# Four-layer network: rotary attention, gated attention, state-space scan, routed experts

A Trainium2 kernel in Tile, and a series of changes to it. Each change is traced through the code, then its result is given.

The kernel keeps 16 token tiles `xs` of [128, 256] in SBUF and adds each layer's result to them, with weights passing through the seven-slot `ring` pool. In the last layer `route`, `count` and `places` give each token two expert places among 47 slots of 128 rows, and `send()` scatters the `xna` rows into the DRAM tile `sent`, which was first filled with filler rows. The expert loop runs skewed: one trip loads rows for slot s + 3, calls `tokens(s)`, `up(s - 1)` and `back(s - 2)`, and `back` scatters 128 result rows into the DRAM tile `done`. `collect` then loads each token's two rows of `done`, weights them and stores the output. Tile derives the semaphores, except among the scatters put in the groups "sends" and "results", which are declared free of dependences on one another.

## The inputs

The reference program's inputs, by name, type and shape:

~~~text
L0_attn_x: float32 [2, 1024, 256]
L0_attn_Wq: float32 [256, 256]
L0_attn_Wk: float32 [256, 256]
L0_attn_Wv: float32 [256, 256]
L0_attn_Wo: float32 [256, 256]
L0_ffn_w_gate_up: float32 [2048, 256]
L0_ffn_w_down: float32 [256, 1024]
L1_attn_Wq: float32 [2048, 256]
L1_attn_Wk: float32 [512, 256]
L1_attn_Wv: float32 [512, 256]
L1_attn_Wo: float32 [256, 2048]
L1_attn_Wkc: float32 [32, 128]
L1_attn_Wgslc: float32 [16, 256]
L1_attn_Wgswa: float32 [16, 256]
L1_ffn_w_gate: float32 [1024, 256]
L1_ffn_w_up: float32 [1024, 256]
L1_ffn_w_down: float32 [256, 1024]
L2_attn_W_in: float32 [256, 4640]
L2_attn_b_in: float32 [4640]
L2_attn_conv_w: float32 [2560, 4]
L2_attn_conv_b: float32 [2560]
L2_attn_A_log: float32 [32]
L2_attn_D_param: float32 [32]
L2_attn_dt_bias: float32 [32]
L2_attn_norm_w: float32 [2048]
L2_attn_W_out: float32 [2048, 256]
L2_attn_b_out: float32 [256]
L2_attn_mup_vector: float32 [4640]
L2_ffn_w1: float32 [704, 256]
L2_ffn_w2: float32 [704, 256]
L2_ffn_w3: float32 [256, 704]
L3_attn_Ws: float32 [256, 32]
L3_attn_Wa: float32 [256, 32]
L3_attn_Wo: float32 [256, 256]
L3_attn_bo: float32 [256]
L3_ffn_router_w: float32 [256, 16]
L3_ffn_W1: float32 [16, 256, 512]
L3_ffn_W2: float32 [16, 512, 256]
~~~

## The kernel

This version passes the check below. Parts that the changes do not touch are left out, as marked.

~~~python
import math
from contextlib import ExitStack
import concourse.bass as bass
import concourse.tile as tile
from concourse import mybir
from concourse._compat import with_exitstack
F32, I32, U32 = mybir.dt.float32, mybir.dt.int32, mybir.dt.uint32
AF = mybir.ActivationFunctionType
ALU = mybir.AluOpType
AX = mybir.AxisListType
PSUM = bass.MemoryType.PSUM
P = 128
B, T, D = 2, 1024, 256
NT = B * T // P
NB = B * T // 512
TPB = 4
QT = T // P
NSLOT = 47
EPS = 1e-5
NEG = -1e30
C_ID, C_NEG, C_GT, C_LE, C_ONE, C_SEL = 0, 128, 256, 384, 512, 640
C_ROW, C_NONE = 776, 778
C_COLS = C_NONE + NSLOT
ROW = D + 2
@with_exitstack
def kernel_body(ctx: ExitStack, tc: tile.TileContext, a: dict, out: bass.AP):
    nc = tc.nc
    V, S, G, PE = nc.vector, nc.scalar, nc.gpsimd, nc.tensor
    keep = ctx.enter_context(tc.tile_pool(name="keep", bufs=1))
    ring = ctx.enter_context(tc.tile_pool(name="ring", bufs=7))
    dram = ctx.enter_context(tc.tile_pool(name="dram", bufs=1, space=bass.MemoryType.DRAM))
    def load(dst, src):
        nc.sync.dma_start(out=dst, in_=src)
    def slot(name):
        return ring.tile([P, 2048], F32, tag="w", name=name)
    def part(t, at, k, m):
        return t[:, at : at + k * m].rearrange("p (k m) -> p k m", k=k)
    def rows(src):
        return src.rearrange("(k p) m -> p k m", p=P)
    def kept(name, shape):
        return keep.tile(shape, F32, tag=name, name=name)
    cst = kept("cst", [P, C_COLS])
    load(cst, a["cst"])
    ident = cst[:, C_ID : C_ID + P]
    negmask = cst[:, C_NEG : C_NEG + P]
    gt = cst[:, C_GT : C_GT + P]
    le = cst[:, C_LE : C_LE + P]
    ones = cst[:, C_ONE : C_ONE + P]
    sel = cst[:, C_SEL : C_SEL + 135]
    xs = []
    xsrc = a["x"].rearrange("b (i p) d -> (b i) p d", p=P)
    for i in range(NT):
        xt = kept(f"x{i}", [P, D])
        nc.scalar.dma_start(out=xt, in_=xsrc[i])
        xs.append(xt)
    sent = dram.tile([NSLOT * P, ROW], F32, tag="sent", name="sent")
    done = dram.tile([2 * B * T + NSLOT * P, D], F32, tag="done", name="done")
    eps_t = kept("eps", [P, 1])
    V.memset(eps_t, EPS)
    def norm(pool, psum, layer, xn_bufs):
        xns, xnT = [], []
        for blk in range(NB):
            mv = pool.tile([P, TPB, 2], F32, tag="mv", name=f"mv{layer}_{blk}", bufs=2)
            for t in range(TPB):
                st = pool.tile([P, 6], F32, tag="st", name=f"st{layer}_{blk}_{t}", bufs=2)
                V.bn_stats(st, xs[blk * TPB + t])
                V.bn_aggr(mv[:, t, :], st)
            sd = pool.tile([P, TPB], F32, tag="sd", name=f"sd{layer}_{blk}", bufs=2)
            S.activation(sd, mv[:, :, 1], AF.Sqrt, bias=eps_t)
            rs = pool.tile([P, TPB], F32, tag="rs", name=f"rs{layer}_{blk}", bufs=2)
            V.reciprocal(rs, sd)
            for t in range(TPB):
                i = blk * TPB + t
                xn = pool.tile([P, D], F32, tag="xn", name=f"xn{layer}_{i}", bufs=xn_bufs)
                V.tensor_scalar(
                    xn, xs[i], mv[:, t, 0:1], rs[:, t : t + 1], op0=ALU.subtract, op1=ALU.mult
                )
                xns.append(xn)
            xt = keep.tile([P, 2, 512], F32, tag=f"xnT{blk}", name=f"xnT{layer}_{blk}")
            for k in range(2):
                pt = psum.tile([P, TPB, P], F32, tag="A", name=f"ln_ps{layer}_{blk}_{k}")
                for t in range(TPB):
                    PE.transpose(pt[:, t, :], xns[blk * TPB + t][:, k * P : (k + 1) * P], ident)
                S.copy(xt[:, k, :], pt.rearrange("p t q -> p (t q)"))
            xnT.append(xt)
        return xns, xnT
    def tok(xnT, i, k):
        return xnT[i // TPB][:, k, (i % TPB) * P : (i % TPB + 1) * P]
    def mm(out_, lhsT, rhs, first, last):
        PE.matmul(out_, lhsT=lhsT, rhs=rhs, start=first, stop=last)
    def add_to_x(i, ps):
        V.tensor_tensor(xs[i], ps, xs[i], ALU.add)
    def psum_pool(name):
        return tc.tile_pool(name=name, bufs=2, space=PSUM, reuse_waits="tile")
    def work_pool(name):
        return tc.tile_pool(name=name, bufs=2, reuse_waits="tile")
    turn = [0]
    def evacuate(dst, src):
        turn[0] += 1
        if turn[0] % 2:
            S.copy(dst, src)
        else:
            V.tensor_copy(dst, src)
    def softmax(pool, sc, n, pr, total, name):
        V.tensor_tensor(sc[:, n - P : n], sc[:, n - P : n], negmask, ALU.add)
        nmax = pool.tile([P, 1], F32, tag="nmax", name=f"nmax{name}", bufs=4)
        V.tensor_reduce(nmax, sc[:, :n], axis=AX.X, op=ALU.max, negate=True)
        S.activation(pr, sc[:, :n], AF.Exp, bias=nmax, accum_out=total)
    def ffn(pool, psum, xnT, layer, nh, gate_w, up_w, down_w, func):
        for blk in range(NB):
            hs = []
            for h, n in enumerate(nh):
                gp = psum.tile([P, 512], F32, tag="A", name=f"g{layer}_{blk}_{h}")
                up = psum.tile([P, 512], F32, tag="S", name=f"u{layer}_{blk}_{h}")
# ... lines 115 to 118 left out
                sg = pool.tile([P, 512], F32, tag="sg", name=f"sg{layer}_{blk}_{h}", bufs=3)
                S.activation(sg[:n], gp[:n], func)
                hT = pool.tile([P, 512], F32, tag="hT", name=f"hT{layer}_{blk}_{h}", bufs=12)
                V.tensor_tensor(hT[:n], up[:n], sg[:n], ALU.mult)
                hs.append(hT)
            for t in range(TPB):
                op = psum.tile([P, D], F32, tag="O", name=f"d{layer}_{blk}_{t}")
# ... lines 126 to 128 left out
    def load_swiglu(gu_src, down_src, layer):
        gu = [slot(f"gu{layer}_{k}") for k in range(2)]
        for k in range(2):
            load(gu[k], gu_src[k * P : (k + 1) * P, :])
        dn = part(slot(f"dn{layer}"), 0, 8, D)
        load(dn, rows(down_src))
        return gu, dn
    w0a, w0b = slot("w0a"), slot("w0b")
# ... lines 137 to 151 left out
    with work_pool("l0") as pool, tc.tile_pool(
        name="l0_ps", bufs=1, space=PSUM, reuse_waits="tile"
    ) as psum:
        tabs = pool.tile([P, 2, T], F32, tag="tabs", name="tabs0", bufs=1)
# ... lines 156 to 161 left out
        turned = [
            [dram.tile([2 * P, T], F32, tag=f"{what}{b}", name=f"{what}{b}") for what in ("qd", "kd")]
            for b in range(B)
        ]
        nms = [pool.tile([P, 4, 4, 32], F32, tag=f"nm{n}", name=f"nm0_{n}", bufs=1) for n in range(2)]
        for nm in nms:
            G.memset(nm, 0.0)
        acc = psum.tile([P, 2, 256], F32, tag="O", name="acc0")
        def banks(of, n_, name):
            return [of.tile([P, 512], F32, tag=f"{name}{n}", name=f"{name}{n}") for n in range(n_)]
        m0 = banks(psum, 1, "m0_")[0]
        free = [m0]
        def pe(out_, lhsT, rhs, first, last):
            tc.keep_in_program_order(PE.matmul(out_, lhsT=lhsT, rhs=rhs, start=first, stop=last))
        def pe_t(out_, in_):
            tc.keep_in_program_order(PE.transpose(out_, in_, ident))
        def bank():
            free.append(free.pop(0))
            return free[-1]
        def rotary(b, w_, c):
# ... lines 182 to 188 left out
            rot = pool.tile([P, 2, 256], F32, tag="rot", name=f"rot{w_}{b}_{c}", bufs=3)
            t2 = pool.tile([P, 2, 256], F32, tag="t2", name=f"t2{w_}{b}_{c}")
# ... lines 191 to 198 left out
        def fetch(b, g):
            both = []
            for w_ in range(2):
                t_ = pool.tile([P, T], F32, tag="qk", name=f"qk{b}_{g}_{w_}", bufs=8)
                G.memset(t_, float(w_))
                for j in range(4):
                    load(t_[32 * j + 1 : 32 * j + 17, :], turned[b][w_].rearrange("(r h) t -> h r t", h=16)[4 * g + j])
                both.append(t_)
            qk[b, g] = both
        def values(b, j):
# ... lines 209 to 212 left out
            for t in range(2):
                v = pool.tile([P, 16 * 17 + 15], F32, tag="v", name=f"v0_{b}_{2 * j + t}", bufs=10)
# ... lines 215 to 220 left out
        def maxima(mx, b, g, qt, c, w):
# ... lines 222 to 234 left out
            else:
                m2 = pool.tile([P, 4, 1], F32, tag="m2", name=f"m2{b}{g}{qt}{c}", bufs=4)
                V.tensor_reduce(m2, mx[:, :, :w], axis=AX.X, op=ALU.max, negate=True)
                V.tensor_tensor(dst, dst, m2, ALU.min)
        def take_off(mx, b, g, h):
            q = qk[b, g][0]
            for t in range(4):
                pe_t(mx[:, 0, t * P : (t + 1) * P], nms[g % 2][:, t].rearrange("p j r -> p (j r)"))
            cols = slice(h * 512, (h + 1) * 512)
            V.tensor_tensor(q[:, cols], mx[:, 0, :], q[:, cols], ALU.add)
        def scores(sc, b, pair, jp, qc, kb):
# ... lines 246 to 253 left out
            pT = pool.tile([P, 2, 2, 256], F32, tag="pT", name=f"pT{b}_{pair}_{jp}_{qc}_{kb}", bufs=3)
# ... lines 255 to 273 left out
        def keep_sums(b, pair, jp, qc, kb):
            if kb == 2 * qc + 1:
                if qc == 0:
                    os_[b, pair, jp] = pool.tile([P, T], F32, tag="o", name=f"oT{b}_{pair}_{jp}", bufs=4)
                S.copy(os_[b, pair, jp][:, 256 * qc : 256 * qc + 256], acc[:, qc % 2, :])
        def divide(b, pair, jp, h):
# ... lines 280 to 284 left out
            rc = pool.tile([P, 16], F32, tag="rc", name=f"rc0_{n_}")
            V.reciprocal(rc, ot.rearrange("p t (s r) -> p (t s) r", r=32)[:, :, 0])
            rx = pool.tile([P, 16, 32], F32, tag="t2", name=f"rx0_{n_}")
            G.tensor_copy(rx, rc.unsqueeze(2).to_broadcast([P, 16, 32]))
            def back():
                rp = bank()
                for t in range(4):
                    pe_t(rp[:, t * P : (t + 1) * P], rx[:, 4 * t : 4 * t + 4].rearrange("p s r -> p (s r)"))
                cols = slice(512 * h, 512 * h + 512)
                V.tensor_tensor(o[:, cols], o[:, cols], rp, ALU.mult)
            return back
        def project(b, pair, qt):
            i = b * QT + qt
            yp = bank()[:, :D]
            for jp in range(2):
                pe(yp, os_[b, pair, jp][:, qt * P : (qt + 1) * P], wo0[:, 2 * pair + jp, :], jp == 0, jp == 1)
            add_to_x(i, yp)
        hid = {}
        def hidden(blk, h):
# ... lines 304 to 309 left out
            th = pool.tile([P, 256], F32, tag="th", name=f"th{blk}_{h}")
            S.activation(th, ps[:, 0], AF.Tanh, scale=0.5)
            V.scalar_tensor_tensor(th, th, 1.0, ps[:, 0], op0=ALU.add, op1=ALU.mult)
            hT = pool.tile([P, 256], F32, tag="hT", name=f"hT{blk}_{h}", bufs=10)
            V.tensor_tensor(hT, ps[:, 1], th, ALU.mult)
            hid[blk, h] = hT
        def down(blk, t):
            op = bank()[:, :D]
            def some(h0):
                for h in range(h0, h0 + 4):
                    pe(op, hid[blk, h][:, t * P : (t + 1) * P], dn0[:, h, :], h == 0, h == 7)
                if h0 == 0:
                    return 1.7, lambda: some(4)
                add_to_x(2 * blk + t, op)
            return some(0)
# ... lines 325 to 365 left out
        LEAD, PER = 30, 40
        waiting = [None]
        def round_(n, mx, sc):
            m = n - LEAD
            if n % PER == LEAD + 1 and n // PER + 1 < len(pairs):
                b, pair = pairs[n // PER + 1]
                fetch(b, 2 * pair)
                fetch(b, 2 * pair + 1)
            if n == 32:
                soon.extend(
                    (1.7, lambda w_=w_, c=c: rotary(1, w_, c)) for c in range(0, T, 256) for w_ in range(2)
                )
            now = None
            if 0 <= m < len(second_pass):
                now = (*second_pass[m], scores(sc, *second_pass[m]))
# ... lines 381 to 385 left out
            if n < len(first_pass):
                b, g, qt, c, w = first_pass[n]
                if qt % 4 == 3 and c + w == (qt + 1) * P:
                    take_off(mx, b, g, qt // 4)
            if waiting[0]:
                b, pair, jp, qc, kb, _ = waiting[0]
                keep_sums(b, pair, jp, qc, kb)
                if kb == 2 * qc + 1 and qc % 2:
                    def division(b=b, pair=pair, jp=jp, h=qc // 2):
                        back = divide(b, pair, jp, h)
                        soon.insert(0, (0.45, back))
                    soon.append((1.2, division))
                    if jp == 1:
                        for qt in range(4 * (qc // 2), 4 * (qc // 2) + 4):
                            soon.append((0.85, lambda b=b, pair=pair, qt=qt: project(b, pair, qt)))
                if (b, pair, jp, qc) == (0, 1, 1, 3) and kb % 2:
                    soon.insert(0, (1.7, lambda j=kb // 2: values(1, j)))
            waiting[0] = now
        def phase(name):
            return tc.tile_pool(name=name, bufs=1, space=PSUM, reuse_waits="tile")
# ... lines 406 to 409 left out
        with phase("l0_max") as xp:
            mx = xp.tile([P, 4, 512], F32, tag="X", name="mx0")
            with phase("l0_lead") as some:
                free[1:] = banks(some, 2, "lead")
                for n in range(LEAD):
                    round_(n, mx, None)
                while begun:
                    fill(1.7)
                free[:] = [m0]
            with phase("l0_sc") as yp:
                sc = yp.tile([P, 2, 2, 256], F32, tag="Y", name="sc0")
# ... lines 421 to 430 left out
    w1k, w1v = part(w1kv, 0, 2, 512), part(w1kv, 1024, 2, 512)
    load(w1k, rows(a["L1_wk"]))
    load(w1v, rows(a["L1_wv"]))
    for k in range(2):
        load(w1o[k], rows(a["L1_wo"][k * 1024 : (k + 1) * 1024, :]))
    w1g = kept("w1g", [P, 2, 32])
    load(w1g, rows(a["L1_wg"]))
    with work_pool("l1n") as pool, psum_pool("l1n_ps") as psum:
        none = pool.tile([P, D], F32, tag="none", name="none", bufs=1)
        G.memset(none, 0.0)
        nowhere = pool.tile([P, NSLOT, 2], F32, tag="nowhere", name="nowhere", bufs=1)
        G.memset(nowhere, -P)
        G.tensor_copy(nowhere[:, :, 0], cst[:, C_NONE : C_NONE + NSLOT])
        slots = sent.rearrange("(s p) d -> p s d", p=P)
        nc.scalar.dma_start(out=slots[:, :, :D], in_=none.unsqueeze(1).to_broadcast([P, NSLOT, D]))
        nc.scalar.dma_start(out=slots[:, :, D:], in_=nowhere)
        V.tensor_scalar_mul(w1k, w1k, 1.0 / math.sqrt(128.0))
        _, xnT = norm(pool, psum, 1, 5)
    with work_pool("l1") as pool, tc.tile_pool(
        name="l1_ps", bufs=1, space=PSUM, reuse_waits="tile"
    ) as psum:
        tabs = pool.tile([P, 2, T], F32, tag="tabs", name="tabs1", bufs=1)
        load(tabs, a["L1_rope"])
        gu1, dn1 = load_swiglu(a["L1_gu"], a["L1_dn"], 1)
        def pe(out_, lhsT, rhs, first, last):
            tc.keep_in_program_order(PE.matmul(out_, lhsT=lhsT, rhs=rhs, start=first, stop=last))
        def pe_t(out_, in_):
            tc.keep_in_program_order(PE.transpose(out_, in_, ident))
        m1 = psum.tile([P, 512], F32, tag="M", name="m1")
        free = [m1]
        def bank():
            free.append(free.pop(0))
            return free[-1]
        gate = pool.tile([P, NT, 16], F32, tag="gate", name="gate1", bufs=1)
        def gates1():
# ... lines 466 to 469 left out
            sg = pool.tile([P, NT, 32], F32, tag="t2", name="sg1")
            S.activation(sg, gp, AF.Sigmoid)
            V.tensor_tensor(gate, sg[:, :, :16], sg[:, :, 16:], ALU.add)
        def rope(dst, ps, cols, name):
            V.tensor_tensor(dst, ps, tabs[:, 0, cols], ALU.mult)
            t2 = pool.tile([P, 512], F32, tag="t2", name=f"t2{name}")
            V.tensor_tensor(t2[0:64], ps[64:128], tabs[64:128, 1, cols], ALU.mult)
            V.tensor_tensor(t2[64:128], ps[0:64], tabs[0:64, 1, cols], ALU.mult)
            G.tensor_tensor(dst, dst, t2, ALU.add)
        groups = [(b, g) for b in range(B) for g in range(4)]
        kTs, qTs, vgs = {}, {}, {}
        def key(b, g, h):
            if (b, g) not in kTs:
                kTs[b, g] = pool.tile([P, T], F32, tag="k1", name=f"kT1_{b}_{g}")
# ... lines 484 to 488 left out
        def query(b, g, j, h):
            if (b, g, j) not in qTs:
                qTs[b, g, j] = pool.tile([P, T], F32, tag="q1", name=f"qT1_{b}_{g}_{j}", bufs=8)
# ... lines 492 to 497 left out
        def value(b, g, h):
            if (b, g) not in vgs:
                vgs[b, g] = pool.tile([P, QT, P], F32, tag="v1", name=f"v1_{b}_{g}")
# ... lines 501 to 505 left out
        def projections(b, g):
            return (
                [lambda h=h: key(b, g, h) for h in range(2)]
                + [lambda j=j, h=h: query(b, g, j, h) for j in range(4) for h in range(2)]
                + [lambda h=h: value(b, g, h) for h in range(2)]
            )
        def phase(name):
            return tc.tile_pool(name=name, bufs=1, space=PSUM, reuse_waits="tile")
        with phase("l1_open") as some:
            free[1:] = [some.tile([P, 512], F32, tag=f"o{n}", name=f"o1_{n}") for n in range(6)]
# ... lines 516 to 519 left out
        with phase("l1_main") as main:
            def scores(b, g, qt, j):
# ... lines 522 to 524 left out
                sc = main.tile([P, T], F32, tag="S", name=f"sc{nm}", bufs=2)
# ... lines 526 to 529 left out
                pr = pool.tile([P, 512 * (1 + long)], F32, tag=f"pr{long}", name=f"pr{nm}", bufs=7)
                total = pool.tile([P, 1], F32, tag="total", name=f"total{nm}", bufs=4)
                softmax(pool, sc, n, pr[:, :n], total, nm)
                r = pool.tile([P, 1], F32, tag="r", name=f"r{nm}", bufs=4)
# ... lines 534 to 539 left out
            def outputs(b, g, qt, prs):
                nm = f"1_{b}_{g}_{qt}"
                made = {}
                def turn(kb):
                    tp = main.tile([P, 4, P], F32, tag="T", name=f"tp{nm}_{kb}", bufs=2)
                    for j in range(4):
                        pe_t(tp[:, j, :], prs[j][:, kb * P : (kb + 1) * P])
                    made[kb] = pool.tile([P, 4, P], F32, tag="pT1", name=f"pT{nm}_{kb}", bufs=3)
                    with tc.high_priority():
                        (V.tensor_copy if kb % 2 else S.copy)(made[kb], tp)
                def product(kb):
                    if kb == 0:
                        made["op"] = main.tile([P, 4, P], F32, tag="O", name=f"op{nm}")
# ... lines 553 to 557 left out
                    if kb == qt:
                        oT = pool.tile([P, 4, P], F32, tag="oT1", name=f"oT{nm}")
# ... lines 560 to 562 left out
                def project(oT):
                    yp = bank()[:, :D]
                    for j in range(4):
                        h = 4 * g + j
                        pe(yp, oT[:, j, :], w1o[h // 8][:, h % 8, :], j == 0, j == 3)
                    add_to_x(b * QT + qt, yp)
# ... lines 569 to 647 left out
    with work_pool("l2") as pool, tc.tile_pool(
        name="l2_ps", bufs=2, space=PSUM, reuse_waits="tile"
    ) as psum:
# ... lines 651 to 665 left out
        def pe(out_, lhsT, rhs, first, last):
            tc.keep_in_program_order(PE.matmul(out_, lhsT=lhsT, rhs=rhs, start=first, stop=last))
        def pe_t(out_, in_):
            tc.keep_in_program_order(PE.transpose(out_, in_, ident))
        def act(*args, **kw):
            tc.keep_in_program_order(S.activation(*args, **kw))
        def small(tag, blk, shape=(P, 2, 32), bufs=1):
            return pool.tile(list(shape), F32, tag=tag, name=f"{tag}_{blk}", bufs=bufs)
        def bank(tag, shape, name):
            return psum.tile(shape, F32, tag=tag, name=name, bufs={"A": 3, "S": 3, "Y": 2}[tag])
        hist = pool.tile([P, 20, 3], F32, tag="hist", name="hist", bufs=1)
        state = pool.tile([P, 2, 4, 64], F32, tag="state", name="state", bufs=1)
        N2, PB = 8, 4
        quads, bcs, dts, gates = {}, {}, {}, {}
        def tokens(blk):
            c = 256 * (blk % 2)
            return xnT[blk // 2], slice(c, c + 256)
        def by_quad(v, q):
            return v.rearrange("p (a g n) -> p a g n", a=2, g=4)[:, :, q, :]
        def steps2(blk):
            xb, cols = tokens(blk)
            dp = bank("S", [P, 2, 32], f"dp_{blk}")
            for t in range(2):
                for k in range(2):
                    at = cols.start + t * P
                    pe(dp[:, t, :], xb[:, k, at : at + P], w2r[:, k, 512:544], k == 0, k == 1)
            def heads(row):
                return pd[:, row, :].unsqueeze(1).to_broadcast([P, 2, 32])
            u = small("u", blk)
# ... lines 695 to 721 left out
        def project(blk, f):
            xb, cols = tokens(blk)
            if f >= 16:
                if f == 16:
                    bcs[blk] = pool.tile([P, 4, 256], F32, tag="bc", name=f"bc_{blk}")
                dst = bcs[blk][:, f - 16 : f - 14, :]
            else:
                q, half = (f % 8) // 2, f // 8
                if half == 0:
                    quads[blk, q] = pool.tile([P, 4, 256], F32, tag="xx", name=f"xx_{blk}_{q}", bufs=11)
# ... lines 732 to 738 left out
            xp = pool.tile([P, 2, 259], F32, tag="xp", name=f"xp{blk}_{f}")
# ... lines 740 to 761 left out
        def silu(t_):
            tf = t_.rearrange("p f t -> p (f t)")
            act(tf, tf, AF.Silu)
        made = {}
        def prepare(blk, t, hs, fill, now):
# ... lines 767 to 773 left out
            def decay(q, a):
                g = q + 4 * a
                dm = pool.tile([P, 4, P], F32, tag="dm", name=f"dm{nm}_{g}")
# ... lines 777 to 782 left out
                ml = pool.tile([P, 4, P], F32, tag="ml", name=f"ml{nm}_{g}", bufs=6)
                act(ml, lp, AF.Exp)
                c["ml"][q, a] = ml
            def times_dt(q):
# ... lines 787 to 789 left out
                xd = pool.tile([P, 8, 64], F32, tag="xd", name=f"xd{nm}_{q}", bufs=3)
# ... lines 791 to 797 left out
            def from_start(a):
                dAx = pool.tile([P, 4, 4, 32], F32, tag="dAx", name=f"dAx{nm}_{a}")
# ... lines 800 to 804 left out
                cd = pool.tile([P, 4, P], F32, tag="cd", name=f"cd{nm}_{a}", bufs=3)
                act(cd, rp, AF.Exp)
                if a == 0:
                    c["carry"] = pool.tile([P, 2, 4], F32, tag="carry", name=f"carry{nm}")
# ... lines 809 to 813 left out
            def to_end():
                ep = bank("S", [P, 32], f"ep{nm}")
                pe(ep, gt, dAc, True, True)
                de = pool.tile([P, 32], F32, tag="de", name=f"de{nm}")
# ... lines 818 to 821 left out
                bt = pool.tile([P, 2, P], F32, tag="bt", name=f"bt{nm}")
# ... lines 823 to 856 left out
        def scan(blk, t, hs):
# ... lines 858 to 863 left out
            if not last:
                for q in qs:
                    xe = pool.tile([P, 8, 64], F32, tag="xe", name=f"xe{nm}_{q}")
# ... lines 867 to 873 left out
            def dst(n, a, j):
                return yps[n][64 * (j % 2) : 64 * (j % 2) + 64, a, j // 2, :]
# ... lines 876 to 917 left out
        def gate(blk, f):
# ... lines 919 to 925 left out
            zs = pool.tile([P, 2, 256], F32, tag="zs", name=f"zs{blk}_{f}", bufs=3)
# ... lines 927 to 931 left out
        def square(blk, f):
            zs, y = gates[blk, f]
            act(zs, y, AF.Square)
# ... lines 935 to 946 left out
        def scales(blk):
            rs = gates[blk]
            act(rs, rs, AF.Sqrt, scale=1.0 / 256.0, bias=eps_t)
            V.reciprocal(rs, rs)
# ... lines 951 to 989 left out
        def sizes(n):
            V.tensor_reduce(
                ab[:, n : n + 1], tern[f"w{n + 1}"], axis=AX.XY, op=ALU.add, apply_absolute_value=True
            )
        def thresholds(ns, tp):
            pe(tp, ones, ab[:, ns], True, True)
            V.tensor_scalar(th[:, 0, ns], tp, 1.0 / (704 * 256), 1e-8, op0=ALU.mult, op1=ALU.add)
            V.tensor_scalar_mul(th[:, 1, ns], th[:, 0, ns], -0.5)
            V.tensor_scalar_mul(th[:, 0, ns], th[:, 0, ns], 0.5)
        def ternary(pool, n):
            wf = tern[f"w{n + 1}"].rearrange("p k m -> p (k m)")
            low = pool.tile([P, 1536], F32, tag="low", name=f"low{n}", bufs=1)[:, : wf.shape[1]]
            V.tensor_scalar(low, wf, th[:, 1, n : n + 1], None, op0=ALU.is_lt)
            V.scalar_tensor_tensor(wf, wf, th[:, 0, n : n + 1], low, op0=ALU.is_gt, op1=ALU.subtract)
# ... lines 1004 to 1021 left out
                def outputs(t):
                    return [lambda t=t, q=q: output(prv, t, (q, q + 4)) for q in range(4)]
# ... lines 1024 to 1032 left out
                        def gated(n=n):
                            gate(prv, xorder[n])
                            if n:
                                square(prv, xorder[n - 1])
# ... lines 1037 to 1066 left out
                    def fill():
                        for _ in range(share):
                            if work:
                                work.pop(0)()
                    def now():
                        if blk % PB == 0 and i == 0 and blk:
                            V.memset(state, 0.0)
                        scan(blk, t, hs)
# ... lines 1075 to 1082 left out
    def pe(out_, lhsT, rhs, first, last):
        tc.keep_in_program_order(PE.matmul(out_, lhsT=lhsT, rhs=rhs, start=first, stop=last))
    def pe_t(out_, in_):
        tc.keep_in_program_order(PE.transpose(out_, in_, ident))
    osrc = out.rearrange("b (i p) d -> (b i) p d", p=P)
    with work_pool("l3") as pool, tc.tile_pool(
        name="l3_ps", bufs=2, space=PSUM, reuse_waits="tile"
    ) as shared:
        def bank(name):
            return shared.tile([P, 512], F32, tag="M", name=name)
        def one(tag, shape, dt=F32):
            return pool.tile(shape, dt, tag=tag, name=tag, bufs=1)
# ... lines 1095 to 1113 left out
        def column(r, i):
            return i // TPB * 8 + r * TPB + i % TPB
        def normalise(blk):
            mv = pool.tile([P, TPB, 2], F32, tag="mv", name=f"mv3_{blk}")
            for t in range(TPB):
                st = pool.tile([P, 6], F32, tag="st", name=f"st3_{blk}_{t}")
                V.bn_stats(st, xs[blk * TPB + t])
                V.bn_aggr(mv[:, t, :], st)
            sd = pool.tile([P, TPB], F32, tag="sd", name=f"sd3_{blk}")
            S.activation(sd, mv[:, :, 1], AF.Sqrt, bias=eps_t)
            rs = pool.tile([P, TPB], F32, tag="rs", name=f"rs3_{blk}")
            V.reciprocal(rs, sd)
            for t in range(TPB):
                i = blk * TPB + t
                (G if t % 2 and blk < NB - 1 else V).tensor_scalar(
                    xns[i], xs[i], mv[:, t, 0:1], rs[:, t : t + 1], op0=ALU.subtract, op1=ALU.mult
                )
# ... lines 1131 to 1133 left out
        def turned(blk, k):
            if k == 0:
                xnT3[blk] = keep.tile([P, 2, 512], F32, tag=f"xnT{blk}", name=f"xnT3_{blk}")
            pt = bank(f"ln3_{blk}_{k}")
            for t in range(TPB):
                pe_t(pt[:, t * P : (t + 1) * P], xns[blk * TPB + t][:, k * P : (k + 1) * P])
            S.copy(xnT3[blk][:, k, :], pt)
        idx = eidx.unsqueeze(1).to_broadcast([P, TPB, 16])
        def route(blk):
            rp = bank(f"rt{blk}")[:, : TPB * 16].rearrange("p (t e) -> p t e", t=TPB)
# ... lines 1144 to 1146 left out
            lg = pool.tile([P, TPB, 16], F32, tag="lg", name=f"lg{blk}")
            V.tensor_copy(lg, rp)
            for r in range(2):
                mx = tops[:, r, blk * TPB : (blk + 1) * TPB]
                wide = mx.unsqueeze(2).to_broadcast([P, TPB, 16])
                V.tensor_reduce(mx, lg, axis=AX.X, op=ALU.max)
                at = pool.tile([P, TPB, 16], F32, tag="at", name=f"at{blk}_{r}")
                V.tensor_tensor(at, lg, wide, ALU.is_equal)
                V.tensor_tensor(at, at, idx, ALU.mult)
                fi = pool.tile([P, TPB], F32, tag="fi", name=f"fi{blk}_{r}")
                V.tensor_reduce(fi, at, axis=AX.X, op=ALU.min)
                hm = hot[:, column(r, blk * TPB) : column(r, blk * TPB) + TPB, :]
                V.tensor_tensor(
                    hm, idx, fi.unsqueeze(2).to_broadcast([P, TPB, 16]), ALU.is_equal
                )
                if r == 0:
                    V.scalar_tensor_tensor(lg, hm, -3e38, lg, op0=ALU.mult, op1=ALU.add)
        def count(blk):
# ... lines 1165 to 1172 left out
            place = pool.tile([P, 8, 16], F32, tag="place", name=f"place{blk}")
            V.tensor_tensor(place, cp[:, 1], acc[:, cols, :], ALU.add)
            V.tensor_tensor(place, place, hm, ALU.mult)
            V.tensor_reduce(posl[:, cols], place, axis=AX.X, op=ALU.add)
        posi = one("posi", [P, 32], U32)
        whoi = one("whoi", [P, NSLOT], I32)
        def places():
            ends = [one(f"ends{n}", [P, 8 + 16]) for n in range(2)]
# ... lines 1181 to 1183 left out
            V.tensor_tensor(
                more, acc[:, 32, :].unsqueeze(2).to_broadcast([P, 16, 16]),
                steps[:, 0:16].unsqueeze(1).to_broadcast([P, 16, 16]), ALU.is_gt,
            )
            nsl = one("nsl", [P, 16])
# ... lines 1189 to 1199 left out
            first = one("first", [P, 32, 16])
            V.tensor_tensor(first, hot, base.unsqueeze(1).to_broadcast([P, 32, 16]), ALU.mult)
            pos = one("pos", [P, 32])
            V.tensor_reduce(pos, first, axis=AX.X, op=ALU.add)
            V.tensor_tensor(pos, pos, posl, ALU.add)
            V.tensor_copy(posi, pos)
            V.tensor_copy(
                xna[:, :, D + 1].rearrange("p (b t) -> p b t", b=NB),
                pos.rearrange("p (b r t) -> p b r t", b=NB, r=2)[:, :, 0, :],
            )
            past = one("past", [P, NSLOT, 16])
            tc.keep_in_program_order(
                V.tensor_tensor(
                    past, steps[:, 16:].unsqueeze(2).to_broadcast([P, NSLOT, 16]),
                    end.unsqueeze(1).to_broadcast([P, NSLOT, 16]), ALU.is_ge,
                )
            )
            who = one("who", [P, NSLOT])
            V.tensor_reduce(who, past, axis=AX.X, op=ALU.add)
            V.tensor_scalar_min(who, who, 15.0)
            V.tensor_copy(whoi, who)
        def send():
            for i in range(NT):
                for r in range(2):
                    j = column(r, i)
                    it = G.indirect_dma_start(
                        out=sent, out_offset=bass.IndirectOffsetOnAxis(ap=posi[:, j : j + 1], axis=0),
                        in_=xna[:, i, :], in_offset=None, bounds_check=NSLOT * P - 1, oob_is_err=False,
                    )
                    tc.declare_no_dep(it.ins, group="sends", reason="rows of different places")
                    tc.add_to_no_dep_group("sends", it.ins)
        def shares():
            p2 = one("p2", [P, NT])
# ... lines 1233 to 1239 left out
        def state_action(b, h):
            cols = slice(h * 512, (h + 1) * 512)
            pp = bank(f"sa{b}_{h}")
            for k in range(2):
                pe(pp[:64], w3sa[:, k, :], xnT3[2 * b + h][:, k, :], k == 0, k == 1)
            S.activation(sTs[b][0:32, cols], pp[0:32], AF.Copy, scale=1.0 / math.sqrt(32.0))
            S.copy(aTs[b][0:32, cols], pp[32:64])
        xws = {}
        def values(i):
            vp = bank(f"xw{i}")[:, :D]
            for k in range(2):
                pe(vp, tok(xnT3, i, k), w3o[:, k, :], k == 0, k == 1)
            xws[i] = one(f"xw{i}", [P, D])
            S.copy(xws[i], vp)
        def attend(b, ps, wp, qts):
            prs, ahead = {}, list(qts)
            def scores():
                qt = ahead.pop(0)
                n, i = (qt + 1) * P, b * QT + qt
                sc = ps.tile([P, T], F32, tag="S", name=f"sc3_{i}")
# ... lines 1260 to 1262 left out
                pr = wp.tile([P, T], F32, tag="pr3", name=f"pr3_{i}", bufs=3)
                total = wp.tile([P, 1], F32, tag="total3", name=f"total3_{i}", bufs=4)
                softmax(wp, sc, n, pr[:, :n], total, f"3_{i}")
                r = wp.tile([P, 1], F32, tag="r3", name=f"r3_{i}", bufs=4)
                V.reciprocal(r, total)
# ... lines 1268 to 1272 left out
            for qt in qts:
# ... lines 1274 to 1276 left out
                def turn(c):
                    m = min(4, qt + 1 - c)
                    tp = ps.tile([P, 4, P], F32, tag="T", name=f"tp3_{i}_{c}")
                    for kb in range(m):
                        pe_t(tp[:, kb, :], pr[:, (c + kb) * P : (c + kb + 1) * P])
                    made[c] = wp.tile([P, 4, P], F32, tag="pT3", name=f"pT3_{i}_{c}", bufs=3)
# ... lines 1283 to 1299 left out
        with work_pool("ffn2") as fp, tc.tile_pool(
            name="ffn2_ps", bufs=2, space=PSUM, reuse_waits="tile"
        ) as psum:
            load(w3sa, rows(a["L3_wsa"]))
            load(w3o, rows(a["L3_wo"]))
            load(wr, rows(a["L3_router"]))
            load(bo3, a["L3_bo"].partition_broadcast(P))
            load(eidx, a["eidx"].partition_broadcast(P))
# ... lines 1308 to 1310 left out
            def gated(blk, h):
                n, hc = nh[h], slice(h * P, h * P + nh[h])
                gp = psum.tile([P, 512], F32, tag="G", name=f"g2_{blk}_{h}")
                up = psum.tile([P, 512], F32, tag="U", name=f"u2_{blk}_{h}")
# ... lines 1315 to 1317 left out
                sg = fp.tile([P, 512], F32, tag="sg", name=f"sg2_{blk}_{h}", bufs=3)
                S.activation(sg[:n], gp[:n], AF.Sigmoid)
                hs[blk, h] = fp.tile([P, 512], F32, tag="hT", name=f"hT2_{blk}_{h}", bufs=13)
                V.tensor_tensor(hs[blk, h][:n], up[:n], sg[:n], ALU.mult)
            def down(blk, t):
                op = psum.tile([P, D], F32, tag="O", name=f"d2_{blk}_{t}")
                for h, n in enumerate(nh):
                    pe(op, hs[blk, h][:n, t * P : (t + 1) * P], tern["w3"][:n, h, :], h == 0, h == 5)
                add_to_x(blk * TPB + t, op)
            def last_ternary():
                sizes(2)
                thresholds(slice(2, 3), psum.tile([P, 1], F32, tag="O", name="abp3"))
                ternary(fp, 2)
            beside = [last_ternary]
            for blk in range(NB):
                for h in range(6):
                    gated(blk, h)
                    if h == 0 and blk:
                        for t in range(TPB):
                            down(blk - 1, t)
# ... lines 1338 to 1340 left out
                        ] + [lambda blk=blk: route(blk - 1), lambda blk=blk: count(blk - 1)]
                    elif h > 1 and beside:
                        beside.pop(0)()
            last = NB - 1
            for h in range(2):
                state_action(0, h)
# ... lines 1347 to 1359 left out
            count(last)
            places()
            send()
            state_action(1, 1)
            for i in range(10, NT):
                values(i)
        with work_pool("l3w") as wp:
            with tc.tile_pool(name="at0_ps", bufs=2, space=PSUM, reuse_waits="tile") as psum:
                for _ in attend(0, psum, wp, range(QT)):
                    pass
                p1, p2 = shares()
                for _ in attend(1, psum, wp, range(4)):
                    pass
            with tc.tile_pool(name="moe_ps", bufs=2, space=PSUM, reuse_waits="tile") as psum:
                w1s, w2s, xgTs, ehs = {}, {}, {}, {}
                def fetch(s):
                    ex = nc.sync.value_load(whoi[0:1, s : s + 1], min_val=0, max_val=15)
                    we = slot(f"we{s}")
                    w1s[s], w2s[s] = part(we, 0, 2, 512), part(we, 1024, 4, D)
                    load(w1s[s], a["L3_W1"][bass.ds(ex, 1)].rearrange("e (k p) m -> p (e k) m", p=P))
                    load(w2s[s], a["L3_W2"][bass.ds(ex, 1)].rearrange("e (k p) m -> p (e k) m", p=P))
                xgs, rows3 = {}, {}
                def rows_of(s):
                    xgs[s] = wp.tile([P, ROW], F32, tag="xg", name=f"xg{s}", bufs=5)
                    load(xgs[s], sent[s * P : (s + 1) * P, :])
                def tokens(s):
                    xg = xgs.pop(s)
                    tp = psum.tile([P, 2, P], F32, tag="X", name=f"xgp{s}")
                    for k in range(2):
                        pe_t(tp[:, k, :], xg[:, k * P : (k + 1) * P])
                    xgTs[s] = wp.tile([P, 2, P], F32, tag="xgT", name=f"xgT{s}", bufs=3)
                    V.tensor_copy(xgTs[s], tp)
                    row = wp.tile([P, 1], F32, tag="row", name=f"row{s}", bufs=6)
                    G.tensor_scalar(
                        row, xg[:, D + 1 : D + 2], cst[:, C_ROW : C_ROW + 1], float(s * P),
                        op0=ALU.subtract, op1=ALU.is_equal,
                    )
                    G.tensor_scalar(
                        row, row, float(B * T), xg[:, D : D + 1], op0=ALU.mult, op1=ALU.add
                    )
                    rows3[s] = wp.tile([P, 1], U32, tag="rowi", name=f"rowi{s}", bufs=10)
                    G.tensor_copy(rows3[s], row)
                def up(s):
                    hp = psum.tile([P, 4, P], F32, tag="H", name=f"hp{s}")
                    for h in range(4):
                        for k in range(2):
                            pe(hp[:, h, :], w1s[s][:, k, h * P : (h + 1) * P], xgTs[s][:, k, :], k == 0, k == 1)
                    ehs[s] = wp.tile([P, 4, P], F32, tag="eh", name=f"eh{s}", bufs=3)
                    S.activation(ehs[s], hp, AF.Silu)
                def back(s):
                    op = psum.tile([P, D], F32, tag="E", name=f"eo{s}")
                    for h in range(4):
                        pe(op, ehs[s][:, h, :], w2s[s][:, h, :], h == 0, h == 3)
                    y = wp.tile([P, D], F32, tag="ey", name=f"ey{s}", bufs=8)
                    V.tensor_copy(y, op)
                    it = G.indirect_dma_start(
                        out=done, out_offset=bass.IndirectOffsetOnAxis(ap=rows3.pop(s)[:, 0:1], axis=0),
                        in_=y, in_offset=None, bounds_check=2 * B * T + NSLOT * P - 1, oob_is_err=False,
                    )
                    tc.declare_no_dep(it.ins, group="results", reason="rows of different places")
                    tc.add_to_no_dep_group("results", it.ins)
                for s in range(6):
                    fetch(s)
                for s in range(3):
                    rows_of(s)
                for s in range(NSLOT + 2):
                    if s + 3 < NSLOT:
                        rows_of(s + 3)
                    if s + 6 < NSLOT:
                        fetch(s + 6)
                    if s < NSLOT:
                        tokens(s)
                    if 0 <= s - 1 < NSLOT:
                        up(s - 1)
                    if s - 2 >= 0:
                        back(s - 2)
            with tc.tile_pool(name="at1_ps", bufs=2, space=PSUM, reuse_waits="tile") as psum:
                ways = done[: 2 * B * T, :].rearrange("(r i p) d -> p i r d", r=2, p=P)
                def collect(i):
                    y = wp.tile([P, 2, D], F32, tag="back", name=f"back{i}", bufs=4)
                    load(y, ways[:, i])
                    for r, pr_ in enumerate((p2, p1)):
                        V.scalar_tensor_tensor(
                            xs[i], y[:, r], pr_[:, i : i + 1], xs[i], op0=ALU.mult, op1=ALU.add
                        )
                    nc.scalar.dma_start(out=osrc[i], in_=xs[i])
                for _ in attend(1, psum, wp, range(4, QT)):
                    pass
                for i in range(NT):
                    collect(i)
def _constants():
    import numpy as np
    f = np.float32
    r = np.arange(P)
    cst = np.zeros((P, C_COLS), f)
    cst[:, C_ID : C_ID + P] = np.eye(P)
    cst[:, C_NEG : C_NEG + P] = np.where(r[None, :] > r[:, None], NEG, 0.0)
    cst[:, C_GT : C_GT + P] = r[:, None] > r[None, :]
    cst[:, C_LE : C_LE + P] = r[:, None] <= r[None, :]
    cst[:, C_ONE : C_ONE + P] = 1.0
    cst[:, C_SEL + 7] = 1.0
    cst[:, C_ROW] = r
    cst[:, C_NONE:] = 2 * B * T + P * np.arange(NSLOT)[None, :] + r[:, None]
    pos = np.arange(T, dtype=f)
    inv = (f(1.0) / np.power(f(10000.0), np.arange(8, dtype=f) / f(8))).astype(f)
    ang = (pos[:, None] * inv[None, :]).astype(f).astype(np.float64).T
    rope0 = np.stack([np.repeat(np.cos(ang), 16, 0), np.repeat(np.sin(ang), 16, 0)], 1).astype(f)
    inv = (f(1.0) / np.power(f(10000.0), np.arange(0, P, 2, dtype=f) / f(P))).astype(f)
    ang = (pos[:, None] * inv[None, :]).astype(f).astype(np.float64).T
    rope1 = np.stack(
        [
            np.concatenate([np.cos(ang), np.cos(ang)], 0),
            np.concatenate([np.sin(ang), -np.sin(ang)], 0),
        ],
        1,
    ).astype(f)
    eidx = (np.arange(16, dtype=f) - 16.0).astype(f)
    steps = np.concatenate([np.arange(16) * 128, np.arange(NSLOT)]).astype(f)
    return {"cst": cst, "L0_rope": rope0, "L1_rope": rope1, "eidx": eidx, "steps": steps}
def _laid_out(i):
    import numpy as np
    i = {k: np.asarray(v) for k, v in i.items()}
    c = np.ascontiguousarray
    def halves(w):
        return w.reshape(16, 2, 8, D).transpose(1, 2, 0, 3).reshape(256, D).T
    wo = np.zeros((16, 32, D), np.float32)
    wo[:, 1:17] = i["L0_attn_Wo"].T.reshape(2, 2, 2, 2, 16, D).transpose(0, 2, 3, 1, 4, 5).reshape(16, 16, D)
    win, b_in, mup = i["L2_attn_W_in"], i["L2_attn_b_in"], i["L2_attn_mup_vector"]
    by_tile = lambda v: v.reshape(-1, P).T
    taps = i["L2_attn_conv_w"].reshape(20, P, 4).transpose(1, 0, 2).reshape(P, 80)
    a = {
# ... lines 1491 to 1500 left out
        "L1_wo": i["L1_attn_Wo"].T,
        "L1_wg": np.concatenate([i["L1_attn_Wgslc"], i["L1_attn_Wgswa"]], 0).T,
        "L1_gu": np.concatenate([i["L1_ffn_w_gate"], i["L1_ffn_w_up"]], 0).T,
        "L1_dn": i["L1_ffn_w_down"].T,
        "L2_win": win,
        "L2_wout": i["L2_attn_W_out"],
        "L2_pf": np.concatenate(
            [
                by_tile(b_in[:4608]),
# ... lines 1510 to 1514 left out
        ),
        "L2_ph": np.stack([b_in[4608:], mup[4608:], i["L2_attn_dt_bias"], i["L2_attn_A_log"]]),
        "L2_nwD": np.concatenate(
            [by_tile(i["L2_attn_norm_w"]), by_tile(np.repeat(i["L2_attn_D_param"], 64))], 1
        ),
        "L2_bout": i["L2_attn_b_out"],
        "L2_w1": i["L2_ffn_w1"].T,
        "L2_w2": i["L2_ffn_w2"].T,
        "L2_w3": i["L2_ffn_w3"].T,
        "L3_wsa": np.concatenate([i["L3_attn_Ws"], i["L3_attn_Wa"]], 1),
        "L3_wo": i["L3_attn_Wo"].T,
        "L3_bo": i["L3_attn_bo"],
# ... lines 1527 to 1531 left out
def kernel(**inputs):
    import concourse.bacc as _bacc
    from concourse.bass_utils import run_bass_kernel_spmd as _run
    nc = _bacc.Bacc("TRN2", target_bir_lowering=False, num_devices=1)
    arrays, args = {}, {}
    for name, v in _laid_out(inputs).items():
        arrays[f"in_{name}"] = v
        args[name] = nc.dram_tensor(
            f"in_{name}", v.shape, mybir.dt.from_np(v.dtype), kind="ExternalInput"
        ).ap()
    out = nc.dram_tensor("out_0", (B, T, D), F32, kind="ExternalOutput").ap()
# ... lines 1543 to 1546 left out
~~~

## The check

Each version is built for the chip and then run in the instruction-level simulator with its race detector on. The run must end, and the outputs must be finite and agree with the reference within bounds. A version can fail by a data race (a PSUM bank conflict among them), a semaphore race, a deadlock, NaN or inf, wrong values, a read of memory that it has not written, or a refusal by the build. The simulator fills memory that was never written with NaN and refuses most reads of bytes that still belong to an earlier tile. Tile gives a tile its slot at its first write; tiles of one tag take their slots in the order in which the code first writes them, while other ready work may be reordered; a deadlock over slots is found when the kernel is built.

## Change 1, to the kernel above

~~~diff
--- before.py
+++ after.py
@@ -1203,10 +1203,6 @@
             V.tensor_reduce(pos, first, axis=AX.X, op=ALU.add)
             V.tensor_tensor(pos, pos, posl, ALU.add)
             V.tensor_copy(posi, pos)
-            V.tensor_copy(
-                xna[:, :, D + 1].rearrange("p (b t) -> p b t", b=NB),
-                pos.rearrange("p (b r t) -> p b r t", b=NB, r=2)[:, :, 0, :],
-            )
             past = one("past", [P, NSLOT, 16])
             tc.keep_in_program_order(
                 V.tensor_tensor(
~~~

The change removes the copy in `places()` that puts the first-choice places from `pos` into column `D + 1` of `xna`. Two things are to be checked: whether column `D + 1` of every `xna` row is written before `send()` reads the row, and whether the `is_equal` in `tokens` still tells a token's first choice from its second, so that each result gets its own row of `done`.

Column `D + 1` of `xna` carries a token's first-choice place. That value comes from `pos`, and the deleted `V.tensor_copy` moved `pos`'s `r = 0` entries into the column for all 16 token tiles. From `V.tensor_copy(posi, pos)` on, the rest of `places()` writes only `past`, `who` and `whoi`. The next call is `send()`. Its 32 scatters take `in_=xna[:, i, :]`, whole rows of `ROW` = 258 columns, so each reads the word at `D + 1` that the deleted copy supplied. The `l3` pool opens after `l2` has closed, so that word lies in SBUF that earlier pools used and still counts as an earlier tile's. The scatter's read of `xna` is refused.

`tokens` subtracts the partition number from that column and compares with `s * P`. Without the place the test cannot reliably mark a first choice, so both results of a token could aim at one row of `done`. This second fault lies behind the first, because `tokens` works on rows that `send()` must deliver.

Verdict: it reads memory that it has not written, or goes out of bounds.

Result: the version read memory that it had not written, or went out of bounds.

~~~text
RuntimeError: Attempt to read data for sbuf tensor xna_19012 (id: 2990) accessed memory that's potentially conflicting with
  - bc_6_16532 (line 726, id: 2744)
~~~

## Change 2, to the kernel above

~~~diff
--- before.py
+++ after.py
@@ -19,8 +19,8 @@
 EPS = 1e-5
 NEG = -1e30
 C_ID, C_NEG, C_GT, C_LE, C_ONE, C_SEL = 0, 128, 256, 384, 512, 640
-C_ROW, C_NONE = 776, 778
-C_COLS = C_NONE + NSLOT
+C_ROW = 776
+C_COLS = 778
 ROW = D + 2
 @with_exitstack
 def kernel_body(ctx: ExitStack, tc: tile.TileContext, a: dict, out: bass.AP):
@@ -54,7 +54,7 @@
         nc.scalar.dma_start(out=xt, in_=xsrc[i])
         xs.append(xt)
     sent = dram.tile([NSLOT * P, ROW], F32, tag="sent", name="sent")
-    done = dram.tile([2 * B * T + NSLOT * P, D], F32, tag="done", name="done")
+    done = dram.tile([3 * B * T + P, D], F32, tag="done", name="done")
     eps_t = kept("eps", [P, 1])
     V.memset(eps_t, EPS)
     def norm(pool, psum, layer, xn_bufs):
@@ -436,14 +436,13 @@
     w1g = kept("w1g", [P, 2, 32])
     load(w1g, rows(a["L1_wg"]))
     with work_pool("l1n") as pool, psum_pool("l1n_ps") as psum:
-        none = pool.tile([P, D], F32, tag="none", name="none", bufs=1)
+        none = pool.tile([P, ROW], F32, tag="none", name="none", bufs=1)
         G.memset(none, 0.0)
-        nowhere = pool.tile([P, NSLOT, 2], F32, tag="nowhere", name="nowhere", bufs=1)
-        G.memset(nowhere, -P)
-        G.tensor_copy(nowhere[:, :, 0], cst[:, C_NONE : C_NONE + NSLOT])
-        slots = sent.rearrange("(s p) d -> p s d", p=P)
-        nc.scalar.dma_start(out=slots[:, :, :D], in_=none.unsqueeze(1).to_broadcast([P, NSLOT, D]))
-        nc.scalar.dma_start(out=slots[:, :, D:], in_=nowhere)
+        G.tensor_scalar_add(none[:, D : D + 1], cst[:, C_ROW : C_ROW + 1], 2.0 * B * T)
+        nc.scalar.dma_start(
+            out=sent.rearrange("(s p) d -> p s d", p=P),
+            in_=none.unsqueeze(1).to_broadcast([P, NSLOT, ROW]),
+        )
         V.tensor_scalar_mul(w1k, w1k, 1.0 / math.sqrt(128.0))
         _, xnT = norm(pool, psum, 1, 5)
     with work_pool("l1") as pool, tc.tile_pool(
@@ -1380,7 +1379,7 @@
                     load(w2s[s], a["L3_W2"][bass.ds(ex, 1)].rearrange("e (k p) m -> p (e k) m", p=P))
                 xgs, rows3 = {}, {}
                 def rows_of(s):
-                    xgs[s] = wp.tile([P, ROW], F32, tag="xg", name=f"xg{s}", bufs=5)
+                    xgs[s] = wp.tile([P, ROW], F32, tag="xg", name=f"xg{s}", bufs=6)
                     load(xgs[s], sent[s * P : (s + 1) * P, :])
                 def tokens(s):
                     xg = xgs.pop(s)
@@ -1389,7 +1388,7 @@
                         pe_t(tp[:, k, :], xg[:, k * P : (k + 1) * P])
                     xgTs[s] = wp.tile([P, 2, P], F32, tag="xgT", name=f"xgT{s}", bufs=3)
                     V.tensor_copy(xgTs[s], tp)
-                    row = wp.tile([P, 1], F32, tag="row", name=f"row{s}", bufs=6)
+                    row = wp.tile([P, 1], F32, tag="row", name=f"row{s}", bufs=4)
                     G.tensor_scalar(
                         row, xg[:, D + 1 : D + 2], cst[:, C_ROW : C_ROW + 1], float(s * P),
                         op0=ALU.subtract, op1=ALU.is_equal,
@@ -1397,7 +1396,7 @@
                     G.tensor_scalar(
                         row, row, float(B * T), xg[:, D : D + 1], op0=ALU.mult, op1=ALU.add
                     )
-                    rows3[s] = wp.tile([P, 1], U32, tag="rowi", name=f"rowi{s}", bufs=10)
+                    rows3[s] = wp.tile([P, 1], U32, tag="rowi", name=f"rowi{s}", bufs=4)
                     G.tensor_copy(rows3[s], row)
                 def up(s):
                     hp = psum.tile([P, 4, P], F32, tag="H", name=f"hp{s}")
@@ -1410,13 +1409,13 @@
                     op = psum.tile([P, D], F32, tag="E", name=f"eo{s}")
                     for h in range(4):
                         pe(op, ehs[s][:, h, :], w2s[s][:, h, :], h == 0, h == 3)
-                    y = wp.tile([P, D], F32, tag="ey", name=f"ey{s}", bufs=8)
+                    y = wp.tile([P, D], F32, tag="ey", name=f"ey{s}", bufs=4)
                     V.tensor_copy(y, op)
                     it = G.indirect_dma_start(
                         out=done, out_offset=bass.IndirectOffsetOnAxis(ap=rows3.pop(s)[:, 0:1], axis=0),
-                        in_=y, in_offset=None, bounds_check=2 * B * T + NSLOT * P - 1, oob_is_err=False,
+                        in_=y, in_offset=None, bounds_check=3 * B * T + P - 1, oob_is_err=False,
                     )
-                    tc.declare_no_dep(it.ins, group="results", reason="rows of different places")
+                    tc.declare_no_dep(it.ins, group="results", reason="rows of different tokens and choices")
                     tc.add_to_no_dep_group("results", it.ins)
                 for s in range(6):
                     fetch(s)
@@ -1436,7 +1435,7 @@
             with tc.tile_pool(name="at1_ps", bufs=2, space=PSUM, reuse_waits="tile") as psum:
                 ways = done[: 2 * B * T, :].rearrange("(r i p) d -> p i r d", r=2, p=P)
                 def collect(i):
-                    y = wp.tile([P, 2, D], F32, tag="back", name=f"back{i}", bufs=4)
+                    y = wp.tile([P, 2, D], F32, tag="back", name=f"back{i}", bufs=6)
                     load(y, ways[:, i])
                     for r, pr_ in enumerate((p2, p1)):
                         V.scalar_tensor_tensor(
@@ -1459,7 +1458,6 @@
     cst[:, C_ONE : C_ONE + P] = 1.0
     cst[:, C_SEL + 7] = 1.0
     cst[:, C_ROW] = r
-    cst[:, C_NONE:] = 2 * B * T + P * np.arange(NSLOT)[None, :] + r[:, None]
     pos = np.arange(T, dtype=f)
     inv = (f(1.0) / np.power(f(10000.0), np.arange(8, dtype=f) / f(8))).astype(f)
     ang = (pos[:, None] * inv[None, :]).astype(f).astype(np.float64).T
~~~

The change fills every slot of `sent` with one `none` tile, whose column `D` names `2 * B * T + p`, resizes `done` and its bounds check, and alters five buffer counts. Two things are to be checked: whether scatters in group `results` from different slots write disjoint rows of `done`, and whether an unfilled row, with zero in column `D + 1`, always gets an index outside the rows `collect` reads.

`none` is one tile broadcast to all 47 slots, so row p of every slot carries 4096 + p in column `D`, whatever the slot. `send()` replaces 4096 of the 47 * 128 = 6016 rows; 1920 keep the fill, and `back` scatters them too. Two slots unfilled at the same p therefore write the same row of `done`. Reusing the four `ey` and `rowi` slots waits for scatter s at the writes of tiles s + 4, which the last four slots do not have, so there scatter s + 1 does not wait for scatter s, and `declare_no_dep` removes the edge between them. `more` counts slots per expert in steps of 128, so an expert leaves at most 127 rows empty, and any slots past the last expert hold filler alone. Unless the routing takes 46 or 47 slots, at least two such slots stand side by side and name the same 128 rows. Their scatters are unordered and write the same rows, a data race; the Trainium skill's DMA page says one queue does not order two DMAs.

With zero in column `D + 1`, `is_equal` asks whether -p equals 128 * s, true only at s = p = 0, giving 6144. Every filler index is at least 4096, and `collect` reads rows 0 to 4095, so this place holds. The contested rows are never read, so a chip's output would be unharmed.

Verdict: it fails with a data race.

Result: the version failed with a data race.

~~~text
RaceCondition: Single-core race (core 0)
WRITE(done_98) without proper synchronization with prior op WRITE(done_98) that updates DMASW3_49 to 160, but this WRITE only waited on DMASW3_49 >= 144. Both are SDMA packets (numbered per (queue, engine) ring, over the whole run, in the order their producers registered them): prior is packet #75 on SWDGE queue 0 (qPoolDynamic) engine 0; current is packet #76 on SWDGE queue 0 (qPoolDynamic) engine 0: same ring (engine 0), but no packet from #75 up to (not including) #76 carries DMB or WB, and a bit on the later packet itself orders nothing before it. Remedy: DMB or WB on the earlier packet (o [cut]
[cut]
~~~

## Change 3, to the kernel above

~~~diff
--- before.py
+++ after.py
@@ -54,7 +54,7 @@
         nc.scalar.dma_start(out=xt, in_=xsrc[i])
         xs.append(xt)
     sent = dram.tile([NSLOT * P, ROW], F32, tag="sent", name="sent")
-    done = dram.tile([2 * B * T + NSLOT * P, D], F32, tag="done", name="done")
+    done = dram.tile([3 * B * T + P, D], F32, tag="done", name="done")
     eps_t = kept("eps", [P, 1])
     V.memset(eps_t, EPS)
     def norm(pool, psum, layer, xn_bufs):
@@ -1380,7 +1380,7 @@
                     load(w2s[s], a["L3_W2"][bass.ds(ex, 1)].rearrange("e (k p) m -> p (e k) m", p=P))
                 xgs, rows3 = {}, {}
                 def rows_of(s):
-                    xgs[s] = wp.tile([P, ROW], F32, tag="xg", name=f"xg{s}", bufs=5)
+                    xgs[s] = wp.tile([P, ROW], F32, tag="xg", name=f"xg{s}", bufs=6)
                     load(xgs[s], sent[s * P : (s + 1) * P, :])
                 def tokens(s):
                     xg = xgs.pop(s)
@@ -1389,7 +1389,7 @@
                         pe_t(tp[:, k, :], xg[:, k * P : (k + 1) * P])
                     xgTs[s] = wp.tile([P, 2, P], F32, tag="xgT", name=f"xgT{s}", bufs=3)
                     V.tensor_copy(xgTs[s], tp)
-                    row = wp.tile([P, 1], F32, tag="row", name=f"row{s}", bufs=6)
+                    row = wp.tile([P, 1], F32, tag="row", name=f"row{s}", bufs=4)
                     G.tensor_scalar(
                         row, xg[:, D + 1 : D + 2], cst[:, C_ROW : C_ROW + 1], float(s * P),
                         op0=ALU.subtract, op1=ALU.is_equal,
@@ -1397,7 +1397,7 @@
                     G.tensor_scalar(
                         row, row, float(B * T), xg[:, D : D + 1], op0=ALU.mult, op1=ALU.add
                     )
-                    rows3[s] = wp.tile([P, 1], U32, tag="rowi", name=f"rowi{s}", bufs=10)
+                    rows3[s] = wp.tile([P, 1], U32, tag="rowi", name=f"rowi{s}", bufs=4)
                     G.tensor_copy(rows3[s], row)
                 def up(s):
                     hp = psum.tile([P, 4, P], F32, tag="H", name=f"hp{s}")
@@ -1410,7 +1410,7 @@
                     op = psum.tile([P, D], F32, tag="E", name=f"eo{s}")
                     for h in range(4):
                         pe(op, ehs[s][:, h, :], w2s[s][:, h, :], h == 0, h == 3)
-                    y = wp.tile([P, D], F32, tag="ey", name=f"ey{s}", bufs=8)
+                    y = wp.tile([P, D], F32, tag="ey", name=f"ey{s}", bufs=4)
                     V.tensor_copy(y, op)
                     it = G.indirect_dma_start(
                         out=done, out_offset=bass.IndirectOffsetOnAxis(ap=rows3.pop(s)[:, 0:1], axis=0),
@@ -1436,7 +1436,7 @@
             with tc.tile_pool(name="at1_ps", bufs=2, space=PSUM, reuse_waits="tile") as psum:
                 ways = done[: 2 * B * T, :].rearrange("(r i p) d -> p i r d", r=2, p=P)
                 def collect(i):
-                    y = wp.tile([P, 2, D], F32, tag="back", name=f"back{i}", bufs=4)
+                    y = wp.tile([P, 2, D], F32, tag="back", name=f"back{i}", bufs=6)
                     load(y, ways[:, i])
                     for r, pr_ in enumerate((p2, p1)):
                         V.scalar_tensor_tensor(
~~~

The change allocates `done` with `3 * B * T + P` rows, leaves the filler indices and the scatter's bounds check as they are, and alters five buffer counts. Two things are to be checked: whether four slots each of `rowi` and `ey` cover the tiles alive between `tokens` and the scatter in `back`, and whether every index that the bounds check admits names a row inside `done`.

`tokens(s)` writes `rowi` tile s, and `back(s)` reads it two trips later, after `tokens(s + 2)`. Three tiles are then live in four slots. Tile s + 4 takes tile s's slot, and that scatter was issued two trips earlier. An `ey` tile is written and scattered inside one `back`, so its slot waits only for the scatter four slots before. Both counts hold.

An unfilled row carries 4096 + 128 * s + p, and -128 beside it never matches `s * P`. The bounds check is 4096 + 6016 - 1 = 10111, so all these indices pass. `done` now has 3 * 2048 + 128 = 6272 rows, 0 to 6271. Slot 16 ends at 6271; slot 17 begins at 6272.

Unfilled rows beyond slot 16 exist for any routing. `more` counts slots per expert in steps of 128, so an expert leaves at most 127 rows empty. Of the 1920 empty rows, 15 other experts account for at most 1905, so slot 46 has some, or is unused entirely. Such a scatter addresses rows outside `done`.

Verdict: it reads memory that it has not written, or goes out of bounds.

Result: the version read memory that it had not written, or went out of bounds.

~~~text
IndexError: indirect indices [6399] address outside the 1605632-element indirect tensor and the bounds check lets them through
~~~

## Change 4, to the kernel above

This one passes the check and is taken as given; later changes start from it.

~~~diff
--- before.py
+++ after.py
@@ -1380,7 +1380,7 @@
                     load(w2s[s], a["L3_W2"][bass.ds(ex, 1)].rearrange("e (k p) m -> p (e k) m", p=P))
                 xgs, rows3 = {}, {}
                 def rows_of(s):
-                    xgs[s] = wp.tile([P, ROW], F32, tag="xg", name=f"xg{s}", bufs=5)
+                    xgs[s] = wp.tile([P, ROW], F32, tag="xg", name=f"xg{s}", bufs=6)
                     load(xgs[s], sent[s * P : (s + 1) * P, :])
                 def tokens(s):
                     xg = xgs.pop(s)
@@ -1389,7 +1389,7 @@
                         pe_t(tp[:, k, :], xg[:, k * P : (k + 1) * P])
                     xgTs[s] = wp.tile([P, 2, P], F32, tag="xgT", name=f"xgT{s}", bufs=3)
                     V.tensor_copy(xgTs[s], tp)
-                    row = wp.tile([P, 1], F32, tag="row", name=f"row{s}", bufs=6)
+                    row = wp.tile([P, 1], F32, tag="row", name=f"row{s}", bufs=4)
                     G.tensor_scalar(
                         row, xg[:, D + 1 : D + 2], cst[:, C_ROW : C_ROW + 1], float(s * P),
                         op0=ALU.subtract, op1=ALU.is_equal,
@@ -1397,7 +1397,7 @@
                     G.tensor_scalar(
                         row, row, float(B * T), xg[:, D : D + 1], op0=ALU.mult, op1=ALU.add
                     )
-                    rows3[s] = wp.tile([P, 1], U32, tag="rowi", name=f"rowi{s}", bufs=10)
+                    rows3[s] = wp.tile([P, 1], U32, tag="rowi", name=f"rowi{s}", bufs=4)
                     G.tensor_copy(rows3[s], row)
                 def up(s):
                     hp = psum.tile([P, 4, P], F32, tag="H", name=f"hp{s}")
@@ -1410,7 +1410,7 @@
                     op = psum.tile([P, D], F32, tag="E", name=f"eo{s}")
                     for h in range(4):
                         pe(op, ehs[s][:, h, :], w2s[s][:, h, :], h == 0, h == 3)
-                    y = wp.tile([P, D], F32, tag="ey", name=f"ey{s}", bufs=8)
+                    y = wp.tile([P, D], F32, tag="ey", name=f"ey{s}", bufs=4)
                     V.tensor_copy(y, op)
                     it = G.indirect_dma_start(
                         out=done, out_offset=bass.IndirectOffsetOnAxis(ap=rows3.pop(s)[:, 0:1], axis=0),
@@ -1436,7 +1436,7 @@
             with tc.tile_pool(name="at1_ps", bufs=2, space=PSUM, reuse_waits="tile") as psum:
                 ways = done[: 2 * B * T, :].rearrange("(r i p) d -> p i r d", r=2, p=P)
                 def collect(i):
-                    y = wp.tile([P, 2, D], F32, tag="back", name=f"back{i}", bufs=4)
+                    y = wp.tile([P, 2, D], F32, tag="back", name=f"back{i}", bufs=6)
                     load(y, ways[:, i])
                     for r, pr_ in enumerate((p2, p1)):
                         V.scalar_tensor_tensor(
~~~

## Change 5, on top of change 4

~~~diff
--- before.py
+++ after.py
@@ -1414,9 +1414,9 @@
                     V.tensor_copy(y, op)
                     it = G.indirect_dma_start(
                         out=done, out_offset=bass.IndirectOffsetOnAxis(ap=rows3.pop(s)[:, 0:1], axis=0),
-                        in_=y, in_offset=None, bounds_check=2 * B * T + NSLOT * P - 1, oob_is_err=False,
+                        in_=y, in_offset=None, bounds_check=3 * B * T + P - 1, oob_is_err=False,
                     )
-                    tc.declare_no_dep(it.ins, group="results", reason="rows of different places")
+                    tc.declare_no_dep(it.ins, group="results", reason="rows of different tokens and choices")
                     tc.add_to_no_dep_group("results", it.ins)
                 for s in range(6):
                     fetch(s)
~~~

The change lowers the bounds check of the scatter into `done` to `3 * B * T + P - 1` and rewords the reason string, leaving `done` and the filler indices alone. Two things are to be checked: whether every index of a real token's result is within the new bound and every row `collect` reads is still written, and whether the scatters in group `results` still write rows disjoint from one another.

`tokens` adds `float(B * T)` = 2048 to the token number in column `D` when column `D + 1` minus the partition equals `s * P`, that is, when the row stands at the token's first-choice place. Second choices so take rows 0 to 2047 and first choices 2048 to 4095. The new bound is 3 * 2048 + 128 - 1 = 6271, above all of them. `collect` reads `done[: 2 * B * T, :]`, exactly those 4096 rows, so each is still written. The group "results" frees only the scatters from one another; the loads in `collect` still depend on them.

An unfilled row carries 4096 + 128 * s + p with -128 beside it, and -128 - p never equals a non-negative `s * P`. These 6016 numbers are all different and none is below 4096. Slots 0 to 16 end at 6271 and are admitted; from slot 17 on they exceed the bound, and `oob_is_err=False` lets such rows be skipped. Skipping only removes writes from a disjoint set. `done` keeps 10112 rows, so every admitted index lies inside it.

Verdict: it passes the check.

Result: the version passed the check.
